# A change to a kernel

A Trainium2 kernel in raw Bass. Each change is traced through the code before it is run; then its result is given, and at the end why.

## The inputs

From the reference program:

~~~python
kernel_name = 'mk_gnn_preln_d1_gnn_r8_00ccca'
_drawn_inputs = setup_inputs
def setup_inputs(seed: int=0):
    np.random.seed(seed)
    _w = jnp.asarray
    def _rec_inputs():
        import jax
        import jax.numpy as jnp
        _gk = jax.random.key(seed)
        x = -0.0003713 + 1 * jax.random.normal(jax.random.fold_in(_gk, 1), (6250, 256), jnp.float32)
        _s = jax.random.randint(jax.random.fold_in(_gk, 2), (50000,), 0, 6250, jnp.int32)
        _d = jax.random.randint(jax.random.fold_in(_gk, 3), (50000,), 0, 6250, jnp.int32)
        _loop = jnp.arange(6250, dtype=jnp.int32)
        src = jnp.concatenate([_s, _d, _loop])
        dst = jnp.concatenate([_d, _s, _loop])
        _o = jnp.argsort(dst, stable=True)
        src = src[_o]
        dst = dst[_o]
        edge_attr_64 = -9.77346e-05 + 0.999888 * jax.random.normal(jax.random.fold_in(_gk, 12), (106250, 64), jnp.float32)
        return (x, src, dst, edge_attr_64)
    x, src, dst, edge_attr_64 = _rec_inputs()
    def _L0_gnn_setup():
        import jax, jax.numpy as jnp
        import numpy as np
        ALPHA = 0.2
        key = jax.random.key(seed)
        ks = jax.random.split(key, 6)
        N, E, F_IN, F_OUT, E_DIM = (6250, 100000, 256, 256, 64)
        h = jax.random.normal(ks[0], (N, F_IN), dtype=jnp.float32)
        e_feat = jax.random.normal(ks[1], (E, E_DIM), dtype=jnp.float32)
        W = jax.random.normal(ks[2], (F_OUT, F_IN), dtype=jnp.float32) * (1.0 / np.sqrt(F_IN))
        A = jax.random.normal(ks[3], (1, 2 * F_OUT + E_DIM), dtype=jnp.float32) * 0.05
        src = jax.random.randint(ks[4], (E,), 0, N, dtype=jnp.int32)
        dst = jax.random.randint(ks[5], (E,), 0, N, dtype=jnp.int32)
        return {'h': h, 'e_feat': e_feat, 'W': W, 'A': A, 'src': src, 'dst': dst}
    _L0_gnn_all = _L0_gnn_setup()
    _L0_gnn_in = {k: v for k, v in _L0_gnn_all.items() if k in ('W', 'A')}
    del _L0_gnn_all
    return {'x': x, 'src': src, 'dst': dst, 'edge_attr_64': edge_attr_64, 'L0_gnn_W': _L0_gnn_in['W'], 'L0_gnn_A': _L0_gnn_in['A']}
def setup_inputs(seed=0):
    import zlib
    import numpy as np
    out = dict(_drawn_inputs(seed))
    spreads = {}
    factors = {}
    for name, (base, spread) in spreads.items():
        noise = np.random.default_rng([zlib.crc32(name.encode()), seed]).standard_normal(out[name].shape)
        drawn = base * np.exp(spread * noise) if base else spread * noise
        out[name] = jnp.asarray(drawn.astype(out[name].dtype))
    for name, factor in factors.items():
        out[name] = (out[name] * factor).astype(out[name].dtype)
    return out
~~~

## The kernel

This version passes the check below. Parts that the changes do not touch are left out, as marked.

~~~python
from contextlib import ExitStack
import concourse.bass as bass
from concourse import mybir
from concourse.alu_op_type import AluOpType as ALU
ACT = mybir.ActivationFunctionType
F32 = mybir.dt.float32
BF16 = mybir.dt.bfloat16
I32 = mybir.dt.int32
I16 = mybir.dt.int16
AX = mybir.AxisListType
SLOPE = 0.2
EPS = 1e-5
# ... lines 13 to 15 left out
HALO = 64
SHARED = 6
PAD_NODE = 10 ** 6
def on_row(table, index_column):
    return dict(in_=table, in_offset=bass.IndirectOffsetOnAxis(ap=index_column, axis=0), out_offset=None)
class Step:
    def __init__(self, c, i=None):
        self.c, self.i = c, i
    def times(self, m, add=0):
        rest = m * self.c + add
        if self.i is None:
            return rest
        assert rest >= 0, "a wait's value stays above zero"
        return UNROLL * m * self.i + rest
    def turns(self, n, d=0):
        rest = (self.c + d) // n
        return rest if self.i is None else UNROLL // n * self.i + rest
    def plus(self, d):
        return Step(self.c + d, self.i)
def wait(engine, semaphore, value):
    if not isinstance(value, int) or value > 0:
        engine.wait_ge(semaphore, value)
def gnn_kernel(nc, x, src, dst, edge_attr, W, A, out):
    N, F = x.shape
    E, FE = edge_attr.shape
    PN = 125
    TN, EP = N // PN, E // PN
    WN = CH = 128
    NW, NC = -(-N // WN), -(-E // CH)
    LAST_N, LAST_E = N - WN * (NW - 1), E - CH * (NC - 1)
    assert N == TN * PN and E == EP * PN and F == 256
    KF = F // 128
    ONE, S, ROW = F, F + 1, F + 2
# ... lines 49 to 56 left out
    G = -(-NC // NW)
    NB = NW
    assert G * (NW - 1) < NC - 1 and NC <= G * NB - 1
    FRONT = 192
    PADDED = FRONT + CH * (NB * G - 2) + CH + HALO
# ... lines 62 to 70 left out
    dst16_pad = nc.dram_tensor("dst16_pad", (NB * G * CH,), I16).ap()
# ... lines 72 to 74 left out
    with ExitStack() as top:
# ... lines 76 to 79 left out
        def sem(name, where=top):
            return where.enter_context(nc.semaphore(name))
        d_all = sb("d_all", [PN, TN], F32)
        d3 = sb("d3", [WN, NW + 3, 3], BF16)
        node_id = sb("node_id", [WN, NW + 3], F32)
        iota = sb("iota", [CH, 3 * WN], F32)
        src_all = sb("src_all", [CH, NB * G], I32)
        rel_all = sb("rel_all", [CH, NB * G], F32)
        flag = sb("flag", [1, 1], I32)
        ae_bc = sb("ae_bc", [CH, FE], F32)
        WT = sb("WT", [128, KF, F], F32)
# ... lines 91 to 96 left out
        with ExitStack() as ctx:
# ... lines 98 to 113 left out
            first_node = sb("first_node", [CH, NB, G], I32, ctx)
# ... lines 115 to 185 left out
            def steps(engine, one):
                for k in range(NS):
                    one(Step(k))
            with nc.Block() as block:
                @block.sync
                def _(sp):
# ... lines 192 to 210 left out
                    for p, n in ((0, FRONT_P), (FRONT_P, PN - 1 - FRONT_P)):
                        sp.dma_start(line[p:p + n, :], bass.AP(tensor=dst.tensor, offset=dst.offset + EP * p,
# ... lines 213 to 224 left out
                    ends = NB * G * CH - CH - E
# ... lines 226 to 236 left out
                def _(pool):
# ... lines 238 to 246 left out
                    nc.gpsimd.iota(first_node[:], pattern=[[WN, NB], [0, G]], base=0,
# ... lines 248 to 251 left out
                    nc.gpsimd.tensor_copy(node_id[:], node_i[:]).then_inc(iotas, 1)
# ... lines 253 to 282 left out
                def _(pe):
# ... lines 284 to 335 left out
                    for k in range(NS):
                        if k == 2:
                            turn_rows()
                        one(Step(k))
# ... lines 340 to 342 left out
                def _(act):
# ... lines 344 to 355 left out
                    def relu(k, j):
# ... lines 357 to 359 left out
                        nc.scalar.activation(hs[:, NT * k.c + j, 0:F], x_all[:, bass.ds(k.times(NT, j), 1), :]
                                             .rearrange("p a f -> p (a f)"), ACT.Relu,
                                             bias=shift[:, h, j:j + 1], scale=rstd[:, h, j:j + 1]).then_inc(h_made, 1)
                    def move(k, q):
                        wait(act, h_turned, k.times(NP, q + 1))
                        nc.scalar.copy(hT[:, q].rearrange("p t f n -> p (t f n)"),
                                       turn_ps[:, q, 0:2 * KF * PN]).then_inc(hT_kept, 1)
                    def one(k):
                        for j in range(2, 8):
# ... lines 369 to 371 left out
                            if j == 7 and k.c + 1 < NS:
                                root(k.plus(1))
                        relu(k, 8)
                        relu(k, 9)
                        if k.c + 1 < NS:
                            relu(k.plus(1), 0)
                            relu(k.plus(1), 1)
                        wait(act, dots_done, k.times(1, 1))
                        nc.scalar.copy(hs[:, NT * k.c:NT * k.c + ON_PE, S], dots_ps[:, :, 0]).then_inc(s_kept, 1)
                        nc.scalar.copy(d_all[:, bass.ds(k.times(NT), ON_PE)], dots_ps[:, :, 1]).then_inc(dots_free, 1)
# ... lines 382 to 385 left out
                    root(Step(0))
                    act.wait_ge(hs_set, 1)
                    relu(Step(0), 0)
                    relu(Step(0), 1)
                    act.wait_ge(wt_turned, 1)
                    nc.scalar.copy(WT[:].rearrange("p a f -> p (a f)"), wt_ps[:]).then_inc(wt_kept, 1)
                    act.sem_inc(dots_free, 1)
                    steps(act, one)
                    for q in range(2):
                        act.wait_ge(rows_turned, q + 1)
                        nc.scalar.copy(src_all[:, 5 * RB * q:5 * RB * (q + 1)],
                                       turned_rows[q][0:CH, 0:5 * RB]).then_inc(src_kept, 1)
                @block.vector
                def _(dve):
# ... lines 400 to 408 left out
                    def edges():
# ... lines 410 to 426 left out
                        for n, (what, op) in enumerate((
                                (rel[:, 1:NB, 0], ALU.min), (rel[:, 0:NW, SHARED + 1], ALU.min),
# ... lines 429 to 438 left out
                    def normal(k, dots_of=None):
                        def between(n):
                            if dots_of is not None and n < ON_DVE:
                                dot(dots_of, n)
                        h = k.c % 2
                        for j in range(NT):
                            if j % GRP == 0:
                                wait(dve, x_in[k.c][j // GRP], 32)
                            nc.vector.bn_stats(stats[:, j, :], x_all[:, bass.ds(k.times(NT, j), 1), :]
# ... lines 448 to 493 left out
                    nc.vector.memset(d3[:], 0.0).then_inc(d3_set, 1)
                    nc.vector.memset(rel_all[:], -float(PAD_NODE)).then_inc(rows_kept, 1)
                    normal(Step(0))
# ... lines 497 to 501 left out
                    def one(k):
                        if k.c + 1 < NS:
                            normal(k.plus(1), k)
# ... lines 505 to 507 left out
                    for k in range(NS):
                        if k == NS - 1:
                            edges()
                        one(Step(k))
# ... lines 512 to 520 left out
def sorted_path(nc, g):
    d_all, d3, node_id, iota, ae_bc, WT, ident, uv_bc, rows, hs, late_d = (g[k] for k in (
        "d_all", "d3", "node_id", "iota", "ae_bc", "WT", "ident", "uv_bc", "rows", "hs", "late_d"))
# ... lines 524 to 528 left out
    WN, CH, NW, NC, NB, G, F, FE, KF, ROW, S, FRONT = (g[k] for k in (
        "WN", "CH", "NW", "NC", "NB", "G", "F", "FE", "KF", "ROW", "S", "FRONT"))
# ... lines 531 to 533 left out
    WIDE = CH + 2 * HALO
# ... lines 535 to 538 left out
    parts = [range(0, 6), range(6, 12), range(12, 17), range(17, 22), range(22, PER_WINDOW)]
    EARLY = 4
    assert RIGHT + G == 22
    def in_window(w, n):
        kb, b = chunk_list[n]
        if w.i is not None:
            return True
        return 0 <= G * (w.c + kb) - 1 + b < NC
    with ExitStack() as ctx:
        def sb(name, shape, dt):
            return ctx.enter_context(nc.sbuf_tensor(name, shape, dt))
        def ps(name, shape):
            return ctx.enter_context(nc.psum_tensor(name, shape, F32))
        def sem(name):
            return ctx.enter_context(nc.semaphore(name))
        FULL = 128
        index = sb("index", [FULL, UNROLL, G], I32)
        product = sb("product", [PN, 2, F], F32)
        d_rows = sb("d_rows", [NW, WN], F32)
        rest = sb("rest", [WN, 2, NW], F32)
        x_now = sb("x_now", [WN, 2, F], F32)
        ef = sb("ef", [CH, 2, G, FE], F32)
        ef_a = sb("ef_a", [CH, G, FE], F32)
        ee = sb("ee", [CH, 2, G], F32)
        r = sb("r", [CH, 2, G + 2], F32)
        dst_bc = sb("dst_bc", [128, 2, GE], I16)
        is_dst = sb("is_dst", [WN, GE + (LEFT + RIGHT) * CH], BF16)
        apart = sb("apart", [WN, GE + (LEFT + RIGHT) * CH], BF16)
        one_col = sb("one_col", [WN, 1], F32)
        d3_now = sb("d3_now", [WN, 2, 3, 3], BF16)
        id_now = sb("id_now", [WN, 2, 3], F32)
        d_dst = sb("d_dst", [CH, G], F32)
        dst_wide = sb("dst_wide", [G, 2, WIDE], I32)
        fall = sb("fall", [G, WIDE - 1], F32)
        cut = sb("cut", [G, 2, WIDE - 1], F32)
        fwd = sb("fwd", [G, WIDE], F32)
        bwd = sb("bwd", [G, WIDE], F32)
        top = sb("top", [G, CH], F32)
        both = sb("both", [CH, 2, G], F32)
        leaky = sb("leaky", [CH, 2, G], F32)
        below = sb("below", [CH, G], F32)
        ex = sb("ex", [CH, 2, G], F32)
        rel = sb("rel", [CH, 2, G], F32)
        wts = sb("wts", [CH, PER_WINDOW, WN], F32)
        den = sb("den", [WN, 2], F32)
        agg = sb("agg", [WN, F], F32)
        aggT = sb("aggT", [128, KF, WN], F32)
        o = sb("o", [WN, 2, F], F32)
        acc = ps("acc", [WN, 2, 512])
        z_ps = ps("z_ps", [WN, F])
        turned_bank = ps("turned_bank", [128, 512])
        aggT_ps = turned_bank[:, 0:KF * WN].rearrange("p (k n) -> p k n", k=KF)
        steps_ps = turned_bank[0:G, KF * WN:KF * WN + WIDE]
        d_ps = ps("d_ps", [CH, 2, 512])
        turn_bank = ps("turn_bank", [CH, 512])
        three_ps = turn_bank[0:G, 0:3 * CH]
        wide_ps = three_ps[:, CH - HALO:2 * CH + HALO]
        top_ps = turn_bank[:, 3 * CH:3 * CH + G]
        held_ps = ps("held_ps", [CH, 512])
        ae_ps, iota_ps = held_ps[:, 0:FE], held_ps[:, FE:FE + 3 * WN]
        d_made = sem("d_made")
        d_out = sem("d_out")
        d_in = sem("d_in")
        d_turned = sem("d_turned")
        split = sem("split")
        x_now_in = [sem(f"x_now_in{h}") for h in range(2)]
        loaded = [sem(f"loaded{h}") for h in range(2)]
        prepared = sem("prepared")
        index_made = sem("index_made")
        d_rows_set = sem("d_rows_set")
        gathered = [sem(f"gathered{s}") for s in range(UNROLL)]
        slot_free = sem("slot_free")
        ef_a_made = sem("ef_a_made")
        ee_made = sem("ee_made")
        ae_kept = sem("ae_kept")
        iota_kept = sem("iota_kept")
        r_cleared = sem("r_cleared")
        r_made = sem("r_made")
        r_passed = sem("r_passed")
        wide_turned = sem("wide_turned")
# ... lines 619 to 624 stand in the diff
        d_kept = sem("d_kept")
        steps_kept = sem("steps_kept")
        d_side_kept = sem("d_side_kept")
        fall_made = sem("fall_made")
        scanned = sem("scanned")
        top_made = sem("top_made")
        top_turned = sem("top_turned")
        near_made = sem("near_made")
        both_made = sem("both_made")
        leaky_made = sem("leaky_made")
        below_made = sem("below_made")
        ex_made = sem("ex_made")
        rel_kept = sem("rel_kept")
        wts_made = sem("wts_made")
        wts_used = sem("wts_used")
        den_made = sem("den_made")
        agg_made = sem("agg_made")
        agg_turned = sem("agg_turned")
        aggT_kept = sem("aggT_kept")
        z_made = sem("z_made")
        o_made = sem("o_made")
        stored = [sem(f"stored{h}") for h in range(2)]
        pool_at = sem("pool_at")
        pe_at = sem("pe_at")
        def steps(engine, one):
            turns = (NW - 2) // UNROLL - 1
            for c in range(UNROLL):
                one(Step(c))
            with engine.Fori(0, turns) as i:
                for c in range(UNROLL):
                    one(Step(UNROLL + c, i))
            for c in range(UNROLL + UNROLL * turns, NW + 2):
                one(Step(c))
        def has(k, d, n):
            return k.i is not None or 0 <= k.c + d < n
        def window_rows(w):
            if w.i is None and w.c == NW - 1:
                return ((0, LAST_N // 16 * 16), (LAST_N // 16 * 16, LAST_N % 16))
            return ((0, WN),)
        def loads_to(k):
            if k.i is None and k.c == NW - 1:
                return 16 * (3 * k.turns(2, 2) + 1)
            return 16 * 3 * k.turns(2, 2)
        def if_sorted(engine, body):
            bad = engine.value_load(flag[0:1, 0:1], min_val=0, max_val=1)
            with engine.If(bad == 0):
                body()
            with engine.Else():
                engine.nop()
        with nc.Block() as block:
            @block.sync
            def _(sp):
                def load(k):
                    h = k.c % 2
                    edges = k.times(GE)
                    wait(sp, prepared, k.times(1, -1))
                    if has(k, 1, NW):
                        sp.dma_start(ef[:, h], edge_attr[bass.ds(edges, GE), :].rearrange(
                            "(g p) c -> p g c", p=CH)).then_inc(loaded[h], 16)
                    else:
                        sp.dma_start(ef[:, h, 0:FULL_CHUNKS], edge_attr[edges:edges + CH * FULL_CHUNKS, :].rearrange(
                            "(g p) c -> p g c", p=CH)).then_inc(loaded[h], 16)
                        sp.dma_start(ef[0:LAST_E, h, FULL_CHUNKS], edge_attr[E - LAST_E:E, :]).then_inc(loaded[h], 16)
                    sp.dma_start(dst_bc[:, h], dst16_pad[bass.ds(edges, GE)].partition_broadcast(128)
                                 ).then_inc(loaded[h], 16)
                    sp.dma_start(dst_wide[:, h], wide_rows(dst_pad, k)).then_inc(loaded[h], 16)
                def wide_rows(padded, k):
                    at = padded[bass.ds(k.times(GE, FRONT - CH - HALO), (G - 1) * CH + WIDE)]
                    return bass.AP(tensor=at.tensor, offset=at.offset, ap=[[CH, G], [1, WIDE]])
                def one(k):
                    h = k.c % 2
                    if has(k, 2, NB):
                        load(k.plus(2))
                    if has(k, -1, NW):
                        w = k.plus(-1)
                        for p, n in window_rows(w):
                            sp.dma_start(x_now[p:p + n, 1 - h], x[bass.ds(w.times(WN, p), n), :]
                                         ).then_inc(x_now_in[1 - h], 16)
                    if has(k, -2, NW):
                        w = k.plus(-2)
                        wait(sp, o_made, k.times(1, -1))
                        for p, n in window_rows(w):
                            sp.dma_start(out[bass.ds(w.times(WN, p), n), :], o[p:p + n, h]).then_inc(stored[h], 16)
                def body():
                    load(Step(0))
                    load(Step(1))
# ... lines 711 to 721 left out
            def _(pool):
                def one(k):
                    s = k.c % UNROLL
                    if not has(k, 0, NW):
# ... lines 726 to 728 left out
                    pool.sem_inc(pool_at, 1)
                    for j in range(G if has(k, 1, NW) else IN_LAST):
                        pool.indirect_dma_start(out=rows[:, s, j, :],
                                                **on_row(table, index[:, s, j:j + 1])).then_inc(gathered[s], 16)
                def body():
                    pool.sem_inc(slot_free, 1)
# ... lines 735 to 737 left out
            def _(pe):
                def targets(k):
                    h = k.c % 2
                    wait(pe, d3_kept, k.times(1, 1))
                    wait(pe, is_dst_made, k.times(3, 3))
                    wait(pe, d_kept, k.times(1, -1))
                    here = [b for b in range(G) if k.i is not None or G * k.c - 1 + b < NC]
                    for b in here:
                        hot = [(is_dst[:, CH * b:CH * b + CH], 1)]
                        if b < LEFT:
                            hot.append((is_dst[:, GE + CH * b:GE + CH * b + CH], 0))
                        if b >= G - RIGHT:
                            at = GE + CH * (LEFT + b - (G - RIGHT))
                            hot.append((is_dst[:, at:at + CH], 2))
                        for n, (one_hot, w) in enumerate(hot):
                            mm = nc.tensor.matmul(d_ps[:, h, 3 * b:3 * b + 3], one_hot, d3_now[:, h, w, :],
                                                  start=(n == 0), stop=(n == len(hot) - 1))
                    mm.then_inc(d_summed, 1)
                def sums(w, part):
                    mine = [n for n in parts[part] if in_window(w, n)]
                    if mine:
                        wait(pe, wts_made, w.times(5, part))
                    first = next(n for n in range(PER_WINDOW) if in_window(w, n))
                    last = max(n for n in range(PER_WINDOW) if in_window(w, n))
                    for n in mine:
                        kb, b = chunk_list[n]
                        chunk = G * (w.c + kb) - 1 + b
                        mm = nc.tensor.matmul(acc[:, w.c % 2, 0:F + 1], wts[:, n, :],
                                              rows[0:CH, chunk // G % UNROLL, chunk % G, 0:F + 1],
                                              start=(n == first), stop=(n == last))
                    if mine:
                        mm.then_inc(wts_used, 1)
                    if part == 0 and mine:
                        pe.wait_ge(wts_used, w.times(5, 0))
                        pe.sem_inc(slot_free, 1)
                def wide(k):
                    h = k.c % 2
                    if has(k, 0, NW):
                        wait(pe, r_made, k.times(1, 1))
                    wait(pe, r_passed, k.times(1))
                    wait(pe, both_made, k.times(1))
                    for n in range(3):
                        mm = nc.tensor.transpose(three_ps[:, CH * n:CH * n + CH], r[:, h, n:n + G], ident[0:CH, 0:CH])
                    mm.then_inc(wide_turned, 1)
                def turn_agg(k):
                    wait(pe, agg_made, k.times(1, 1))
                    wait(pe, aggT_kept, k.times(1))
                    for c in range(KF):
                        mm = nc.tensor.transpose(aggT_ps[:, c, :], agg[:, 128 * c:128 * c + 128], ident[0:WN, 0:WN])
                    mm.then_inc(agg_turned, 1)
                def outer(k):
                    wait(pe, aggT_kept, k.times(1, 1))
                    wait(pe, o_made, k.times(1))
                    for c in range(KF):
                        mm = nc.tensor.matmul(z_ps[:], aggT[:, c, :], WT[:, c, :], start=(c == 0), stop=(c == KF - 1))
                    mm.then_inc(z_made, 1)
                def one(k):
                    w = k.plus(-1)
                    if has(k, -1, NW):
                        wait(pe, agg_made, k.times(1, -2))
                        sums(w, 0)
                        sums(w, 1)
                    if has(k, -2, NW):
                        turn_agg(k.plus(-2))
                    if has(k, -1, NW):
                        sums(w, 2)
                    if has(k, -2, NW):
                        outer(k.plus(-2))
                    if has(k, 0, NB):
                        wide(k)
                    if has(k, -1, NW):
                        sums(w, 3)
                    if has(k, 0, NB):
                        wait(pe, top_made, k.times(1, 1))
                        pe.sem_inc(pe_at, 1)
                        nc.tensor.transpose(top_ps, top[:], ident[0:G, 0:G]).then_inc(top_turned, 1)
                    if has(k, 1, NB):
                        targets(k.plus(1))
                    if has(k, -1, NW):
                        sums(w, 4)
                def body():
                    pe.wait_ge(d_in, 32)
                    nc.tensor.transpose(z_ps[:, 0:NW], d_rows[:], ident[0:NW, 0:NW]).then_inc(d_turned, 1)
                    targets(Step(0))
                    steps(pe, one)
                if_sorted(pe, body)
            @block.scalar
            def _(act):
                def indices(k):
                    nc.scalar.copy(index[:, k.c % UNROLL, :], src_all[:, bass.ds(k.times(G), G)]).then_inc(index_made, 1)
# ... lines 828 to 835 stand in the diff
                    for to, of, w in views:
                        nc.scalar.activation(apart[:, to], dst_bc[0:WN, h, of], ACT.Abs, scale=-1.0,
                                             bias=id_now[:, h, w:w + 1]).then_inc(apart_made, 1)
                    wait(act, d_summed, k.times(1))
                    act.wait_ge(apart_made, k.times(3, 3))
                    for to, of, w in views:
                        nc.scalar.activation(is_dst[:, to], apart[:, to], ACT.Relu, scale=-1.0,
                                             bias=one_col[:]).then_inc(is_dst_made, 1)
                def one(k):
                    h = k.c % 2
                    if has(k, 2, NW):
                        indices(k.plus(2))
                    if has(k, -2, NW):
                        wait(act, den_made, k.times(2, -2))
                        wait(act, agg_turned, k.times(1, -2))
                        nc.scalar.mul(agg[:], acc[:, h, 0:F], den[:, 1:2]).then_inc(agg_made, 1)
                        wait(act, agg_turned, k.times(1, -1))
# ... lines 853 to 888 stand in the diff
                                                ALU.mult).then_inc(ef_a_made, 1)
                    dve.wait_ge(fall_made, k.times(2, 1))
                    nc.vector.tensor_scalar(cut[:, h, :], fall[:], BIG, None, ALU.mult).then_inc(fall_made, 1)
                    if has(k, 0, NW):
                        dve.wait_ge(ef_a_made, k.times(1, 1))
                        nc.vector.tensor_reduce(ee[:, h, :], ef_a[:], AX.X, ALU.add).then_inc(ee_made, 1)
                    dve.wait_ge(fall_made, k.times(2, 2))
                    dve.sem_inc(prepared, 1)
                def weights(w, part):
                    mine = [n for n in parts[part] if in_window(w, n)]
                    if not mine:
                        return
                    wait(dve, wts_used, w.times(5, part - 5) if w.i is not None or w.c else 0)
                    for n in mine:
                        kb, b = chunk_list[n]
                        h = (w.c + kb) % 2
                        at = WN * (1 - kb)
                        ins = nc.vector.tensor_scalar(wts[:, n, :], iota_ps[:, at:at + WN], rel[:, h, b:b + 1],
                                                      ex[:, h, b:b + 1], ALU.is_equal, ALU.mult)
                    ins.then_inc(wts_made, 1)
                def one(k):
                    h = k.c % 2
                    if has(k, -2, NW):
                        dve.wait_ge(wts_used, k.times(5, -6 if has(k, -1, NW) else -7))
                        nc.vector.tensor_scalar(den[:, 0:1], acc[:, h, F:F + 1], TINY, None, ALU.max).then_inc(den_made, 1)
                        dve.wait_ge(den_made, k.times(2, -3))
                        nc.vector.reciprocal(den[:, 1:2], den[:, 0:1]).then_inc(den_made, 1)
                    if has(k, 0, NB):
                        dve.wait_ge(d_summed, k.times(1, 1))
# ... lines 918 to 926 stand in the diff
                        dve.wait_ge(ee_made, k.times(1, 1))
                        nc.vector.tensor_tensor(r[:, h, 2:G + 2], rows[0:CH, s, :, S], ee[:, h, :],
                                                ALU.add).then_inc(r_made, 1)
                        dve.wait_ge(r_made, k.times(1, 1))
                        nc.vector.tensor_copy(r[:, 1 - h, 0:2], r[:, h, G:G + 2]).then_inc(r_passed, 1)
                    if has(k, 0, NB):
                        wait(dve, r_passed, k.times(1))
                        dve.wait_ge(d_kept, k.times(1, 1))
                        nc.vector.tensor_tensor(both[:, 0, :], r[:, h, 1:G + 1], d_dst[:], ALU.add).then_inc(near_made, 1)
                        dve.wait_ge(wide_turned, k.times(1, 1))
                        nc.vector.tensor_tensor_scan(fwd[:, 1:HALO + CH], cut[:, h, 0:HALO + CH - 1],
                                                     wide_ps[:, 1:HALO + CH], -BIG, ALU.add, ALU.max)
                        nc.vector.tensor_tensor_scan(bwd[:, WIDE - 2:HALO - 1:-1], cut[:, h, WIDE - 2:HALO - 1:-1],
                                                     wide_ps[:, WIDE - 2:HALO - 1:-1], -BIG, ALU.add,
                                                     ALU.max).then_inc(scanned, 1)
                        dve.wait_ge(scanned, k.times(1, 1))
                        nc.vector.tensor_tensor(top[:], fwd[:, HALO:HALO + CH], bwd[:, HALO:HALO + CH],
                                                ALU.max).then_inc(top_made, 1)
                        dve.wait_ge(top_turned, k.times(1, 1))
                        nc.vector.tensor_tensor(both[:, 1, :], top_ps, d_dst[:], ALU.add).then_inc(both_made, 1)
                        dve.wait_ge(near_made, k.times(1, 1))
                        dve.wait_ge(both_made, k.times(1, 1))
                        nc.vector.scalar_tensor_tensor(out=leaky[:], in0=both[:], scalar=SLOPE, in1=both[:],
                                                       op0=ALU.mult, op1=ALU.max).then_inc(leaky_made, 1)
                        dve.wait_ge(leaky_made, k.times(1, 1))
                        nc.vector.tensor_tensor(below[:], leaky[:, 0], leaky[:, 1], ALU.subtract).then_inc(below_made, 1)
                        dve.wait_ge(ex_made, k.times(1, 1))
                        dve.wait_ge(rel_kept, k.times(1, 1))
                    if has(k, -1, NW):
                        weights(k.plus(-1), EARLY)
                    if has(k, 0, NW):
                        for part in range(EARLY):
                            weights(k, part)
                    if has(k, -2, NW):
                        wait(dve, x_now_in[h], 16 * k.turns(2) + (0 if has(k, -1, NW) else 16))
                        dve.wait_ge(z_made, k.times(1, -1))
                        wait(dve, stored[h], 16 * k.turns(2, -2))
                        nc.vector.tensor_tensor(o[:, h, :], z_ps[:], x_now[:, h, :], ALU.add).then_inc(o_made, 1)
                    if has(k, 1, NB):
                        edge_terms(k.plus(1))
                def body():
                    nc.vector.memset(one_col[:], 1.0).then_inc(one_set, 1)
                    nc.vector.tensor_copy(ae_ps, ae_bc[:]).then_inc(ae_kept, 1)
                    nc.vector.tensor_copy(iota_ps, iota[:]).then_inc(iota_kept, 1)
                    nc.vector.memset(d_rows[:], 0.0).then_inc(d_rows_set, 1)
                    nc.vector.memset(r[:], 0.0).then_inc(r_cleared, 1)
# ... lines 973 to 980 stand in the diff
                    for n, t in enumerate(late_d):
                        if n >= 2:
                            dve.wait_ge(d_made, n - 1)
                        nc.vector.tensor_tensor_reduce(product[:, n % 2, :], hs[:, t, 0:F], d_side, 1.0, 0.0,
                                                       ALU.mult, ALU.add, d_all[:, t:t + 1]).then_inc(d_made, 1)
                    dve.wait_ge(d_made, len(late_d))
                    dve.sem_inc(slot_free, UNROLL - 1)
                    dve.wait_ge(apart_made, 3)
                    edge_terms(Step(0))
                    dve.wait_ge(d_turned, 1)
                    d_ps_all = z_ps[:, 0:NW]
                    high, mid, low_part = (d3[:, 1:NW + 1, n] for n in range(3))
                    nc.vector.tensor_copy(high, d_ps_all).then_inc(split, 1)
                    dve.wait_ge(split, 1)
                    nc.vector.tensor_tensor(rest[:, 0], d_ps_all, high, ALU.subtract).then_inc(split, 1)
                    dve.wait_ge(split, 2)
                    nc.vector.tensor_copy(mid, rest[:, 0]).then_inc(split, 1)
                    dve.wait_ge(split, 3)
                    nc.vector.tensor_tensor(rest[:, 1], rest[:, 0], mid, ALU.subtract).then_inc(split, 1)
# ... lines 1000 to 1007 stand in the diff
    x, d_all, ae_bc, WT, ident, flag = (g[k] for k in ("x", "d_all", "ae_bc", "WT", "ident", "flag"))
    uv_bc, hs, late_d = (g[k] for k in ("uv_bc", "hs", "late_d"))
    table, state, src, dst, edge_attr, out = (g[k] for k in ("table", "state", "src", "dst", "edge_attr", "out"))
    S, WN, CH, NW, NC, F, FE, KF, ROW, ST, N = (g[k] for k in ("S", "PN", "PN", "TN", "EP", "F", "FE", "KF", "ROW", "ST", "N"))
    DEN, MAX, DCOL = F, F + 1, F + 2
    with ExitStack() as ctx:
        def sb(name, shape, dt):
            return ctx.enter_context(nc.sbuf_tensor(name, shape, dt))
        def ps(name, shape):
            return ctx.enter_context(nc.psum_tensor(name, shape, F32))
        def sem(name):
            return ctx.enter_context(nc.semaphore(name))
        first = sb("first", [WN, 10, ST], F32)
        later = sb("later", [CH, CH], F32)
        ones = sb("g_ones", [CH, CH], F32)
        si = sb("si", [CH, 1], I32)
        di = sb("di", [CH, 1], I32)
        ef = sb("g_ef", [CH, FE], F32)
        efj = sb("g_efj", [CH, FE], F32)
        hg = sb("hg", [CH, ROW], F32)
        sg = sb("sg", [CH, ST], F32)
        sn = sb("sn", [CH, ST], F32)
        col = sb("col", [CH, 8], F32)
        arg = sb("arg", [CH, 2], F32)
        ex = sb("g_ex", [CH, 2], F32)
        rep = sb("rep", [CH, 2, CH], F32)
        row = sb("row", [CH, 2, CH], F32)
        eq = sb("eq", [CH, CH], F32)
        m1 = sb("m1", [CH, CH], F32)
        m2 = sb("m2", [CH, CH], F32)
        wt = sb("g_wt", [CH, CH], F32)
        dup = sb("dup", [CH, CH], F32)
        so = sb("so", [CH, 1], I32)
        row_ps = ps("row_ps", [CH, 2, CH])
        sum_ps = ps("sum_ps", [CH, F + 1])
        st = sb("st", [WN, ST], F32)
        rden = sb("g_rden", [WN, 2], F32)
        agg = sb("g_agg", [WN, F], F32)
        aggT = sb("g_aggT", [128, KF, WN], F32)
        ob = sb("g_ob", [WN, F], F32)
        product = sb("g_product", [WN, 2, F], F32)
        xg = sb("xg", [WN, F], F32)
        aggT_ps = ps("g_aggT_ps", [128, KF, WN])
        z_ps = ps("g_z_ps", [WN, F])
        d_made = sem("g_d_made")
        made = sem("g_made")
        first_out = sem("g_first_out")
        loaded = sem("g_loaded")
        gathered = sem("g_gathered")
        rows_turned = sem("g_rows_turned")
        rep_made = sem("g_rep_made")
        first_ready = sem("g_first_ready")
        arg_made = sem("g_arg_made")
        ex_made = sem("g_ex_made")
        wt_made = sem("g_wt_made")
        summed = sem("g_summed")
        v = sem("g_v")
        new_state = sem("g_new_state")
        scattered = sem("g_scattered")
        state_in = sem("g_state_in")
        agg_made = sem("g_agg_made")
        agg_turned = sem("g_agg_turned")
        aggT_kept = sem("g_aggT_kept")
        z_made = sem("g_z_made")
        den_made = sem("g_den_made")
        ob_made = sem("g_ob_made")
        pool_at = sem("g_pool_at")
        stored = sem("g_stored")
        chunk_ops = 14
        def if_unsorted(engine, body):
            bad = engine.value_load(flag[0:1, 0:1], min_val=0, max_val=1)
            with engine.If(bad == 1):
                body()
            with engine.Else():
                engine.nop()
        with nc.Block() as block:
            @block.sync
            def _(sp):
                def body():
                    sp.sem_inc(first_out, 16)
                    with sp.Fori(0, 5) as b:
                        sp.wait_ge(first_ready, b + 1)
                        sp.dma_start(state.rearrange("(p t) f -> p t f", p=WN)[:, bass.ds(10 * b, 10), :],
                                     first[:]).then_inc(first_out, 16)
                    sp.wait_ge(first_out, 16 * 6)
                    def load(c):
                        sp.dma_start(si[:], src[bass.ds(CH * c, CH)].rearrange("(p a) -> p a", a=1)).then_inc(loaded, 16)
                        sp.dma_start(di[:], dst[bass.ds(CH * c, CH)].rearrange("(p a) -> p a", a=1)).then_inc(loaded, 16)
                        sp.dma_start(ef[:], edge_attr[bass.ds(CH * c, CH), :]).then_inc(loaded, 16)
# ... lines 1097 to 1100 left out
                    sp.sem_inc(stored, 16)
                    sp.sem_inc(ob_made, 1)
                    sp.wait_ge(scattered, 16 * NC)
                    with sp.Fori(0, NW) as w:
                        sp.wait_ge(ob_made, w + 1)
                        sp.dma_start(st[:], state[bass.ds(WN * w, WN), :]).then_inc(state_in, 16)
                        sp.dma_start(xg[:], x[bass.ds(WN * w, WN), :]).then_inc(state_in, 16)
                        sp.wait_ge(ob_made, w + 2)
                        sp.dma_start(out[bass.ds(WN * w, WN), :], ob[:]).then_inc(stored, 16)
# ... lines 1110 to 1112 left out
            def _(pool):
                def body():
# ... lines 1115 to 1119 left out
                    with pool.Fori(0, NC) as c:
                        pool.wait_ge(loaded, 48 * c + 48)
                        pool.sem_inc(pool_at, 1)
# ... lines 1123 to 1125 left out
                        pool.sem_inc(pool_at, 1)
                        pool.indirect_dma_start(out=state, out_offset=bass.IndirectOffsetOnAxis(ap=so[:], axis=0),
# ... lines 1128 to 1151 left out
            def _(act):
                def body():
# ... lines 1154 to 1156 left out
                    with act.Fori(0, NW) as w:
                        act.wait_ge(agg_turned, w + 1)
                        nc.scalar.copy(aggT[:].rearrange("p k n -> p (k n)"),
# ... lines 1160 to 1162 left out
            def _(dve):
                def body():
# ... lines 1165 to 1176 left out
                    with dve.Fori(0, 5) as b:
                        dve.wait_ge(first_out, 16 * b + 16)
                        nc.vector.tensor_copy(first[:, :, DCOL], d_all[:, bass.ds(10 * b, 10)]).then_inc(first_ready, 1)
                    with dve.Fori(0, NC) as c:
# ... lines 1181 to 1216 left out
                        nc.vector.sem_inc(new_state, 1)
# ... lines 1218 to 1244 left out
~~~

## The check

Each version is built for the chip and then run in the instruction-level simulator with its race detector on. The run must end, and the outputs must be finite and agree with the reference within bounds. A version can fail by a data race, a semaphore race, a deadlock, NaN or inf, wrong values, a read of memory that it has not written, or a refusal by the build. The simulator fills memory that was never written with NaN and refuses most reads of bytes that still belong to an earlier tile.

## Change 1, to the kernel above

~~~diff
--- before.py
+++ after.py
@@ -619,6 +619,7 @@
         one_set = sem("one_set")
         id_kept = sem("id_kept")
         d3_kept = sem("d3_kept")
+        d_split = sem("d_split")
         apart_made = sem("apart_made")
         is_dst_made = sem("is_dst_made")
         d_summed = sem("d_summed")
@@ -828,8 +829,11 @@
                 views = ((slice(0, GE), slice(0, GE), 1),
                          (slice(GE, GE + LEFT * CH), slice(0, LEFT * CH), 0),
                          (slice(GE + LEFT * CH, None), slice(GE - RIGHT * CH, GE), 2))
+                def d_parts(k):
+                    nc.scalar.copy(d3_now[:, k.c % 2], d3[:, bass.ds(k.times(1), 3), :]).then_inc(d3_kept, 1)
                 def one_hots(k):
                     h = k.c % 2
+                    nc.scalar.copy(id_now[:, h], node_id[:, bass.ds(k.times(1), 3)]).then_inc(id_kept, 1)
                     act.wait_ge(loaded[h], loads_to(k))
                     wait(act, is_dst_made, k.times(3))
                     wait(act, id_kept, k.times(1, 1))
@@ -853,36 +857,36 @@
                         wait(act, z_made, k.times(1, -2))
                         nc.scalar.copy(aggT[:].rearrange("p k n -> p (k n)"),
                                        turned_bank[:, 0:KF * WN]).then_inc(aggT_kept, 1)
+                    if has(k, 2, NB):
+                        nc.scalar.copy(steps_ps, dst_wide[:, 1 - h]).then_inc(steps_kept, 1)
                     if has(k, 0, NB):
                         wait(act, below_made, k.times(1, 1))
                         nc.scalar.activation(ex[:, h, :], below[:], ACT.Exp).then_inc(ex_made, 1)
                     if has(k, 2, NB):
                         one_hots(k.plus(2))
+                        d_parts(k.plus(2))
                 def body():
                     indices(Step(0))
                     indices(Step(1))
                     act.wait_ge(one_set, 1)
                     one_hots(Step(0))
+                    act.wait_ge(d_split, 1)
+                    d_parts(Step(0))
+                    d_parts(Step(1))
                     one_hots(Step(1))
                     steps(act, one)
                 if_sorted(act, body)
             @block.vector
             def _(dve):
-                def numbers(k):
-                    h = k.c % 2
-                    wait(dve, apart_made, k.times(3, -3))
-                    nc.vector.tensor_copy(id_now[:, h], node_id[:, bass.ds(k.times(1), 3)]).then_inc(id_kept, 1)
-                def d_parts(k):
-                    h = k.c % 2
-                    wait(dve, d_summed, k.times(1, -1))
-                    nc.vector.tensor_copy(d3_now[:, h], d3[:, bass.ds(k.times(1), 3), :]).then_inc(d3_kept, 1)
                 def edge_terms(k):
                     h = k.c % 2
                     dve.wait_ge(loaded[h], loads_to(k))
                     wait(dve, fall_made, k.times(2))
-                    nc.vector.tensor_copy(steps_ps, dst_wide[:, h]).then_inc(steps_kept, 1)
-                    dve.wait_ge(steps_kept, k.times(1, 1))
-                    nc.vector.tensor_tensor(fall[:], steps_ps[:, 0:WIDE - 1], dst_wide[:, h, 1:WIDE],
+                    in_psum = has(k, 1, NB) and (k.i is not None or k.c > 0)
+                    if in_psum:
+                        wait(dve, steps_kept, k.times(1))
+                    left = steps_ps[:, 0:WIDE - 1] if in_psum else dst_wide[:, h, 0:WIDE - 1]
+                    nc.vector.tensor_tensor(fall[:], left, dst_wide[:, h, 1:WIDE],
                                             ALU.subtract).then_inc(fall_made, 1)
                     if has(k, 0, NW):
                         nc.vector.tensor_tensor(ef_a[:], ef[:, h], ae_ps.unsqueeze(1).broadcast_to([CH, G, FE]),
@@ -918,9 +922,6 @@
                         nc.vector.tensor_reduce(d_dst[:], d_ps[:, h, 0:3 * G].rearrange("p (g c) -> p g c", c=3), AX.X, ALU.add).then_inc(d_kept, 1)
                         wait(dve, wts_made, k.times(5, -2))
                         nc.vector.tensor_copy(rel[:, h, :], rel_all[:, bass.ds(k.times(G), G)]).then_inc(rel_kept, 1)
-                    if has(k, 2, NB):
-                        numbers(k.plus(2))
-                        d_parts(k.plus(2))
                     if has(k, 0, NW):
                         s = k.c % UNROLL
                         dve.wait_ge(gathered[s], 16 * G * k.turns(UNROLL, UNROLL) - (0 if has(k, 1, NW) else 16 * (G - IN_LAST)))
@@ -973,8 +974,6 @@
                     dve.wait_ge(ae_kept, 1)
                     dve.wait_ge(iota_kept, 1)
                     dve.wait_ge(r_cleared, 1)
-                    numbers(Step(0))
-                    numbers(Step(1))
                     d_side = z_ps[0:PN, :]
                     nc.vector.tensor_copy(d_side, uv_bc[:, 1, :]).then_inc(d_side_kept, 1)
                     dve.wait_ge(d_side_kept, 1)
@@ -1000,8 +999,7 @@
                     dve.wait_ge(split, 4)
                     nc.vector.tensor_copy(low_part, rest[:, 1]).then_inc(split, 1)
                     dve.wait_ge(split, 5)
-                    d_parts(Step(0))
-                    d_parts(Step(1))
+                    dve.sem_inc(d_split, 1)
                     steps(dve, one)
                 if_sorted(dve, body)
 def general_path(nc, g):
~~~

### Trace

1. The hunks, in order.
 - Semaphores: `d_split` is added.
 - ACT: `d_parts(k)` now copies `d3` to `d3_now[:, k%2]` and raises `d3_kept`. `one_hots(k)` now copies `node_id` to `id_now[:, h]` and raises `id_kept`.
 - ACT `one(k)`: a copy of `dst_wide[:, 1 - h]` into `steps_ps` (columns from KF*WN of PSUM `turned_bank`), raising `steps_kept`, before the exp. `d_parts(k.plus(2))` comes after `one_hots(k.plus(2))`.
 - ACT `body`: a wait on `d_split`, then `d_parts` for 0 and 1 between the two `one_hots`.
 - DVE: `numbers` and `d_parts` go, with their waits on `apart_made` and `d_summed`. `edge_terms` no longer writes `steps_ps`; it reads it when `in_psum`, else `dst_wide`.
 - DVE `one` and `body`: the calls go; `d_split` is raised after `split` reaches 5.

2. Sizes. N = 6250 and WN = 128 give NW = 49 = NB. E = 106250 gives NC = 831 and G = 17. `assert RIGHT + G == 22` gives RIGHT = 5.

3. Do the counts of `steps_kept` agree? ACT step k copies window k+1 when `has(k, 2, NB)`, so k = 0..46 and windows 1..47. `in_psum` holds for windows 1..47: window 0 fails `k.c > 0`, and window 48 fails `has(k, 1, NB)`. Window m waits for `steps_kept` m, which is the copy of ACT step m-1. Window 1 waits 1, window 20 waits 20, window 47 waits 47. Inside the loop k reaches at most 43, so window k+1 is at most 44 and `k.i is not None` is consistent. The counts fit.

4. Is `dst_wide[:, 1 - h]` loaded when ACT copies it? `one_hots(k+1)` ran on ACT at step k-1, or in `body` for k = 0, and waited `act.wait_ge(loaded[h], loads_to(k))` for window k+1. The next overwrite of that half is `load(k+3)`, which waits `prepared` at k+2. That is raised by `edge_terms(k+1)` after its subtraction, which waited for this very copy. Closed by `dve.sem_inc(prepared, 1)` following `dve.wait_ge(fall_made, k.times(2, 2))`.

5. Are `id_now` and `d3_now` safe on ACT? `id_now[h]` for window k was last read by the Abs activations of window k-2; `act.wait_ge(apart_made, k.times(3, 3))` in that earlier call saw them finish. `wait(act, id_kept, k.times(1, 1))` guards the new reads. `d3_now[h]` for window k was last read by `targets(k-2)`, the (k-1)th raise of `d_summed`; `one_hots(k)` just before waits `d_summed` at k. For windows 0 and 1 the source is complete through `d_split`, raised after `dve.wait_ge(split, 5)`. Plain ACT copies of fp32 and bf16 in SBUF and a 4-byte write to PSUM are legal: the PSUM page of the Trainium skill lets ScalarE write 4-byte dtypes there.

6. Does the start deadlock? ACT does `one_hots(0)`, whose `d_summed` wait is zero, and raises `apart_made` to 3. DVE then passes `dve.wait_ge(apart_made, 3)`; `edge_terms(0)` needs no `steps_kept`. DVE splits `d` and raises `d_split`. ACT does `d_parts(0)` and `d_parts(1)`; PE does `targets(0)`; `one_hots(1)` passes `d_summed` 1. DVE step 0 needs `steps_kept` 1 only for `edge_terms(1)` at its end, and ACT step 0 raises it with no wait in front. No cycle appears.

7. Does the removal of the `apart_made` wait expose `dst_bc`? `load(m)` waits `prepared` m-1, from `edge_terms(m-2)` at the end of DVE step m-3. That step waits `ex_made` at m-2, and ACT's exp of step m-3 follows `one_hots(m-2)`, which itself waited `apart_made`. For m = 2, `edge_terms(0)` is behind `apart_made` 3. Closed by those waits.

8. Is `steps_ps` free when ACT overwrites it? It has only one buffer. ACT step k writes window k+1 there; DVE reads window k from it in `edge_terms(k)`, at the end of DVE step k-1. For k >= 2, ACT first does `wait(act, den_made, k.times(2, -2))`. At k = 20 that is 38, the second raise for window 18, made in DVE step 20. DVE had by then passed `fall_made` 2*20+2 = 42 in `edge_terms(20)`, so the read is over. The middle and last trips are ordered.

9. What about k = 0 and k = 1, where `has(k, -2, NW)` is false? At k = 0 window 0 never touches `steps_ps`, so there is no reader. At k = 1 ACT performs `indices(Step(3))`, which is only a copy, then immediately `nc.scalar.copy(steps_ps, dst_wide[:, 0])` for window 2. DVE's `edge_terms(1)` reads window 1 from `steps_ps` at the end of DVE step 0. The order must come from something ACT waited on earlier.

10. The waits of ACT step 0, one by one.
 - `below_made` 1: raised in DVE step 0 before the weights and before `edge_terms(1)`.
 - `loaded[0]` at `loads_to(2)`: `load(2)` waits `prepared` 1, which is `edge_terms(0)`, not 1.
 - `is_dst_made`, `id_kept` and `apart_made`: raised by ACT itself.
 - `d_summed` 2: from `targets(1)` in PE step 0, which waits `d3_kept` 2, `is_dst_made` 6 and `d_kept` 0. Before it PE waited `top_made` 1 and, in `wide(0)`, `r_made` 1. All of these precede `edge_terms(1)` on DVE.
 None follows `nc.vector.tensor_tensor(fall[:], left, ...)` of window 1.

11. Could the reverse path order them? `steps_kept` 1 orders DVE's read after ACT's first copy, and nothing orders that read before ACT's second copy. `prepared` 2 would, through `load(3)` and `loaded[1]`, but ACT waits for that only in `one_hots(3)`, after the step-1 copy. While ACT does the six activations of `one_hots(2)`, DVE does weight parts 0 to 3 and then the subtraction, so nothing fixes which arrives first. The accesses are a ScalarE write and a VectorE read of the same bytes in one bank and quadrant; the PSUM page of the Trainium skill says the hardware does not arbitrate this. Finding: an unordered write after read on `steps_ps` at ACT step 1.

12. Other users of `turned_bank`: at step k ACT waits `agg_turned` k-1 before reading `aggT_ps`, and copies `steps_ps` afterwards. DVE's read waits for that copy, so it meets neither ACT's `aggT` read nor that transpose. The next transpose, `turn_agg(k-1)`, needs `agg_made` k, which follows `den_made` of DVE step k+1, after the read. Closed.

13. The direct subtraction for windows 0 and 48 takes two int32 SBUF operands starting at partition 0 and writes fp32 `fall`. Node numbers and a pad of 10**6 are below 2^24, so VectorE's fp32 arithmetic keeps them exact.

14. Forecast: counts, startup and the other handoffs hold. The single `steps_ps` buffer is protected only by `den_made`, which ACT first waits for at step 2, so the step-1 copy races with `edge_terms(1)`. The missing order is present on every schedule, and a race detector should report it before any value is compared. Wrong values for window 1 would be a later consequence.

Verdict before the run: it fails with a data race (chance of passing: 6 in 100).

### Result

The version failed with a data race.

~~~text
PsumBankConflict: PSUM bank conflict (core 0): Activation WRITE(turned_bank) and the earlier DVE READ(turned_bank) both use PSUM bank 3, partitions 0-31, and nothing orders them: the earlier instruction is DVE instruction #275 and engine Activation is only synchronized with DVE instructions through #258.
Prior Instruction I-3506 : DVE TensorTensor wait:S[steps_kept]>=1 out=[dt.float32@fall_set:[[255, 17], [1, 255]]] in=[dt.float32@turned_bank_set+256:[[512, 17], [1, 255]], dt.int32@dst_wide_set+257:[[512, 17], [1, 255]]] op=AluOpType.subtract  update:S[fall_made]++1
Current Instruction I-2981 : ACT TensorCopy out=[dt.float32@turned_bank_set+256:[[512, 17], [1, 256]]] in=[dt.int32@dst_wide_set:[[512, 17], [1, 256]]]  update:S[steps_kept]++1
~~~

## Trying a fix

Step 11 found it. The message's DVE #275 is window 1's subtraction (`steps_kept` >= 1, `dst_wide` offset 257); I-2981 is ACT's step-1 copy from half 0. ACT is synchronized only through #258. Waiting for `fall_made` 2k+1 before each copy supplies the release.

~~~diff
--- before.py
+++ after.py
@@ -859,4 +859,5 @@
                                        turned_bank[:, 0:KF * WN]).then_inc(aggT_kept, 1)
                     if has(k, 2, NB):
+                        wait(act, fall_made, k.times(2, 1))
                         nc.scalar.copy(steps_ps, dst_wide[:, 1 - h]).then_inc(steps_kept, 1)
                     if has(k, 0, NB):
~~~

The subtraction of window k raises `fall_made` to 2k+1, so each copy now follows the previous reader. At step 1 the value is 3, whose subtraction needs `steps_kept` 1 and `ex_made` 1, both from ACT step 0; no cycle forms. Step 0's count 1 precedes `d_split`, and later steps already have `den_made`. DVE raises `fall_made` in a waited chain, so no semaphore race is expected. A fault hidden behind the first remains the main risk. Chance of passing: 90 in 100.

The patched version passed the check.

The pass confirms the added order at ACT step 1 and shows no fault behind it; the patched version was not run on a chip. The wait cures the fault. At k = 0 `d_split` already gives this order, and from k = 2 `den_made` does. It gives up the overlap of ACT's second copy with DVE's step-0 work before the subtraction. Moving the copy behind `one_hots(k.plus(2))` would also order it, but was not run.

## Why change 1 failed

In the passing kernel DVE both wrote and read `steps_ps`, and `wait(dve, fall_made, k.times(2))` kept each overwrite behind the last read. Moving the write to ACT left that wait with the reader. By the PSUM page of the Trainium skill, ScalarE and VectorE on one bank and quadrant need an order. A chip can be harmed, by a collision or by overwritten data; whether the two overlap in time there is not run.

The trace in hindsight. Steps 9 to 11 decided the verdict, and they hold: step 9 named the unguarded copy, step 10 went through the waits before it, and step 11 named the pair. Step 8's counts hold on recount: 38 is window 18's second raise of `den_made`, and 42 closes `edge_terms(20)`. The pass of the patched version bears out, for the simulator, steps 3 to 7, 12 and 13 on counts, start and handoffs. Step 13's claim about the contents of `dst_wide` rested partly on left-out lines, which likely write the padding. Step 14's wrong values for window 1 were not seen, since the race was reported first.

To carry over. When a write to a single buffer moves to another engine than its reader, check that each overwrite is ordered after the previous read, directly or through other waits, on every trip. Look above all at the first trips, where a conditional wait that protects the later ones may be skipped.
